# A change to a kernel

A Trainium2 kernel in Tile for eight cores. Each change is traced through the code before it is run; then its result is given, and at the end why.

## The inputs

From the reference program:

~~~python
kernel_name = 'mk_sandwich_d2_jaxref_r8_3f8e07'
~~~

The reference program's inputs, by name, type and shape, before any split over the cores:

~~~text
L0_attn_x: bfloat16 [1, 2048, 128]
L0_attn_w_qkv: bfloat16 [384, 128]
L0_attn_w_proj: bfloat16 [128, 128]
L0_attn_b_proj: bfloat16 [128]
L0_ffn_gate_w: bfloat16 [8, 128]
L0_ffn_expert_w: bfloat16 [8, 128, 128]
L1_attn_Wq: bfloat16 [128, 128]
L1_attn_bq: bfloat16 [128]
L1_attn_Wk: bfloat16 [128, 128]
L1_attn_bk: bfloat16 [128]
L1_attn_Wv: bfloat16 [128, 128]
L1_attn_bv: bfloat16 [128]
L1_attn_Wo: bfloat16 [128, 128]
L1_attn_bo: bfloat16 [128]
L1_ffn_w_router: bfloat16 [128, 8]
L1_ffn_w_gating: bfloat16 [128, 8]
L1_ffn_w_gate: bfloat16 [8, 128, 512]
L1_ffn_w_up: bfloat16 [8, 128, 512]
L1_ffn_w_down: bfloat16 [8, 512, 128]
~~~

## The kernel

This version passes the check below.

~~~python
import heapq
import numpy as np
import concourse.bass as bass
import concourse.tile as tile
from concourse import mybir
F32 = mybir.dt.float32
BF16 = mybir.dt.bfloat16
U32 = mybir.dt.uint32
I32 = mybir.dt.int32
ALU = mybir.AluOpType
ACTF = mybir.ActivationFunctionType
AX = mybir.AxisListType
GROUP = [list(range(8))]
EPS = 1e-5
SCALE = 8.0 ** -0.5
L_LO, L_HI = 1e-20, 1e30
CHUNKS = [(0, 128), (128, 64), (192, 64)]
BIG = 1e30
def input_shard_spec():
    return {}
def kernel(tc: tile.TileContext, ins: dict, outs: list) -> None:
    nc = tc.nc
    out = outs[0]
    full = {k: v[tuple(slice(None) for _ in v.shape)] for k, v in ins.items()}
    K(nc, tc, full, out).run()
def width(ap):
    n = 1
    for d in ap.shape[1:]:
        n *= d
    return n
def estimate(eng, op, args, kw):
    out = kw.get("out", args[0] if args else None)
    if out is None or not hasattr(out, "shape"):
        return 0.1
    n = width(out)
    if eng == "tensor":
        if op == "transpose":
            return out.shape[1] / 1200
        if kw["lhsT"].shape[0] <= 64 and kw["rhs"].shape[0] == 64:
            return 0.016 + n / 4000 if n <= 18 else 0.05 + n / 2000
        return 0.01 + n / 2000
    if eng == "scalar":
        return 0.055 + n / 1200
    if eng == "vector":
        if op in ("bn_stats", "tensor_reduce"):
            n = width(args[1])
        return 0.1 + n / 960 if op != "copy16" else 0.1
    if eng == "gpsimd":
        if kw.get("op") == ALU.pow:
            return 0.35 + 0.16 * n
        return 0.18 + n / (1000 if op == "memset" else 500)
    return 0.0
class Engine:
    def __init__(self, eng, name, sched):
        self.eng, self.name, self.sched = eng, name, sched
    def __getattr__(self, op):
        f = getattr(self.eng, op)
        if not callable(f) or op.startswith("remote") or op in ("partition_id", "dma_start"):
            return f
        def call(*args, **kw):
            self.sched.traced(self.name, estimate(self.name, op, args, kw))
            return f(*args, **kw)
        return call
class Core:
    def __init__(self, nc, sched):
        self.nc = nc
        for name in ("tensor", "vector", "scalar", "gpsimd"):
            setattr(self, name, Engine(getattr(nc, name), name, sched))
    def __getattr__(self, k):
        return getattr(self.nc, k)
class Threads:
    def __init__(self):
        self.heap, self.n, self.now, self.cur, self.last = [], 0, 0.0, 0.0, None
        self.low, self.lows, self.highs = False, set(), set()
        self.free = dict.fromkeys(("tensor", "vector", "scalar", "gpsimd"), 0.0)
    def traced(self, eng, cost):
        start = max(self.free[eng], self.cur + (0.15 if self.last not in (None, eng) else 0.0))
        self.cur = self.free[eng] = start + cost
        self.last = eng
    def fork(self):
        self.cur, self.last = self.now, None
    def spawn(self, gen, at=None, low=None):
        self.n += 1
        if low is not None:
            (self.lows if low else self.highs).add(self.n)
        heapq.heappush(self.heap, (self.now if at is None else at, self.n, gen))
    def run(self):
        while self.heap:
            self.now, n, gen = heapq.heappop(self.heap)
            if n in self.lows:
                due = min([t for t, m, _ in self.heap if m in self.highs], default=1e9)
                if due < self.now + 0.3:
                    heapq.heappush(self.heap, (due + 0.05, n, gen))
                    continue
            assert self.now < 1000
            self.fork()
            self.low = n in self.lows
            _a = self.nc.next_id()
            dt = next(gen, None)
            print('@@', gen.__name__, n, self.now, _a, self.nc.next_id(), ' '.join('%.2f' % v for v in self.free.values()), flush=True)
            if dt is None:
                continue
            if isinstance(dt, At):
                at = max(dt.t, self.now)
            elif dt == 0:
                at = self.now
            elif self.last is None:
                at = self.now + dt
            else:
                at = self.cur + (0.05 if self.last == "scalar" else 0.15)
            heapq.heappush(self.heap, (at, n, gen))
class At:
    def __init__(self, t):
        self.t = t
def drain(g):
    for _ in g:
        pass
class K:
    def __init__(self, nc, tc, ins, out):
        self.threads = Threads()
        self.nc, self.tc, self.ins, self.out = Core(nc, self.threads), tc, ins, out
        self.slots, self.banks, self.busy = [0.0, 0.0], [], 0
        self.exps = [0.0]
    def run(self):
        tc = self.tc
        with (
            tc.sbuf_pool(name="const", bufs=1) as self.cp,
            tc.sbuf_pool(name="work", bufs=2) as self.wp,
            tc.sbuf_pool(name="ptile", bufs=4) as self.pp,
            tc.psum_pool(name="ps_s", bufs=2) as self.ps_s,
            tc.psum_pool(name="ps_o", bufs=2) as self.ps_o,
            tc.psum_pool(name="ps_m", bufs=2) as self.ps_m,
        ):
            self.body()
    def m_tile(self, shape, dt=F32):
        return self.ps_m.tile(shape, dt, name="misc")
    def slot(self, shape, dt=F32):
        th = self.threads
        while True:
            n = sum(t <= th.now for t in self.slots)
            if n > (th.low and self.busy > 0):
                break
            yield At(min([th.now + 0.1] + [t for t in self.slots if t > th.now]))
        self.slots.pop(0)
        return self.m_tile(shape, dt)
    def bank(self):
        th = self.threads
        while True:
            for b in self.banks:
                if b[0] <= th.now:
                    self.banks.remove(b)
                    return b[1], b[1]
            if sum(t <= th.now for t in self.slots) > (th.low and self.busy > 0):
                self.slots.pop(0)
                return self.m_tile([128, 512])[:], None
            yield At(min([th.now + 0.1] + [t for t in self.slots if t > th.now]))
    def rel_bank(self, h):
        if h is None:
            self.rel()
        else:
            self.banks.append((self.threads.cur, h))
            self.banks.sort(key=lambda b: b[0])
    def rel(self):
        self.slots.append(self.threads.cur)
        self.slots.sort()
    def transpose_to(self, dst, src, eng=None):
        nc = self.nc
        n = src.shape[1]
        p = src.shape[0]
        t = self.m_tile([n, p], BF16)
        nc.tensor.transpose(t[:], src, self.ident[:p, :p])
        (eng or nc.vector).tensor_copy(dst, t[:])
    def rsqrt(self, v, name, eps=EPS):
        nc = self.nc
        p, n = v.shape[0], v.shape[1]
        r = self.wp.tile([128, n], F32, name=name)
        if eps is not None:
            ve = self.wp.tile([128, n], F32, name=name + "e")
            nc.gpsimd.tensor_scalar(ve[:p], v, eps, None, op0=ALU.add)
            v = ve[:p]
        nc.gpsimd.tensor_tensor(r[:p], v, self.mhalf[:p, 0:n], op=ALU.pow)
        return r
    def stats(self, src, tag):
        nc = self.nc
        p = src.shape[0]
        st = self.wp.tile([128, 6], F32, name="st" + tag)
        mv = self.wp.tile([128, 2], F32, name="mv" + tag)
        nc.vector.bn_stats(st[:p], src)
        nc.vector.bn_aggr(mv[:p], st[:p])
        return mv
    def col(self, name):
        return self.wp.tile([128, 1], F32, name=name)
    def cov2(self, a, b, tag):
        p = a.shape[0]
        junk = self.wp.tile([128, 128], F32, name="junk")
        c = self.col("cov" + tag)
        self.nc.vector.scalar_tensor_tensor(junk[:p], a, 2.0 / 128, b, op0=ALU.mult, op1=ALU.mult, accum_out=c[:p])
        return c
    def var_sum(self, va, ra, c2, vb, tag):
        nc = self.nc
        p = va.shape[0]
        t, v = self.col("vs" + tag), self.col("vt" + tag)
        nc.vector.tensor_scalar(t[:p], va, ra, c2, op0=ALU.mult, op1=ALU.add)
        nc.vector.tensor_scalar(v[:p], t[:p], ra, vb, op0=ALU.mult, op1=ALU.add)
        return v
    def body(self):
        nc, tc, ins, cp, wp = self.nc, self.tc, self.ins, self.cp, self.wp
        x = ins["L0_attn_x"]
        nc.scalar.preload_act_table_set("exp_and_others")
        xall = cp.tile([128, 16, 128], BF16, name="xall")
        xsrc = x[0].rearrange("(p t) c -> p t c", t=16)
        wqkv0 = cp.tile([128, 3, 128], BF16, name="wqkv0")
        groups = [(0, 2), (2, 2), (4, 4), (8, 4), (12, 4)]
        nc.sync.dma_start(out=xall[:, 0:2, :], in_=xsrc[:, 0:2, :])
        nc.sync.dma_start(out=wqkv0[:], in_=ins["L0_attn_w_qkv"].rearrange("(a p) c -> p a c", a=3))
        pid = nc.scalar.partition_id()
        xo = cp.tile([128, 2, 128], BF16, name="xo")
        xv = x[0].rearrange("(h i r) ch -> i h r ch", h=2, r=8)
        nc.scalar.dma_start(out=xo[:, 0, :], in_=xv[:, 0, bass.ds(pid, 1), :].rearrange("i r ch -> i (r ch)"))
        for t0, n in groups[1:]:
            nc.sync.dma_start(out=xall[:, t0:t0 + n, :], in_=xsrc[:, t0:t0 + n, :])
        nc.scalar.dma_start(out=xo[:, 1, :], in_=xv[:, 1, bass.ds(pid, 1), :].rearrange("i r ch -> i (r ch)"))
        tab = np.zeros((8, 128, 16), np.float32)
        kr, ki = np.divmod(np.arange(128), 16)
        for r in range(8):
            tab[r] = (8 * ki + kr)[:, None] <= (8 * np.arange(16) + r)[None, :]
        dtab = nc.inline_tensor(tab, name="dmask_tab")
        dm32 = cp.tile([128, 16], F32, name="dm32")
        nc.scalar.dma_start(out=dm32[:], in_=dtab[bass.ds(pid, 1), :, :])
        rtab = np.zeros((8, 128, 8), np.float32)
        for r in range(8):
            rtab[r] = np.where(np.arange(8) <= r, 0.0, -BIG)[None, :]
        rtab = nc.inline_tensor(rtab, name="rmask_tab")
        self.rm32 = cp.tile([128, 8], F32, name="rm32")
        nc.scalar.dma_start(out=self.rm32[:], in_=rtab[bass.ds(pid, 1), :, :])
        ones = cp.tile([128, 512], BF16, name="ones")
        nc.vector.memset(ones[:, 0:256], 1.0)
        nc.vector.memset(ones[:, 256:512], 1.0)
        self.ones = ones
        self.ident = cp.tile([128, 128], BF16, name="ident")
        nc.gpsimd.affine_select(out=self.ident[:], in_=ones[:, 0:128], pattern=[[-1, 128]], compare_op=ALU.is_equal,
                                fill=0.0, base=0, channel_multiplier=1)
        self.mhalf = cp.tile([128, 4], F32, name="mhalf")
        nc.vector.memset(self.mhalf[:], -0.5)
        hm8 = cp.tile([128, 16], BF16, name="hm8")
        nc.gpsimd.affine_select(out=hm8[:], in_=ones[:, 0:16], pattern=[[-8, 16]], compare_op=ALU.is_ge,
                                fill=0.0, base=0, channel_multiplier=1)
        nc.gpsimd.affine_select(out=hm8[:], in_=hm8[:], pattern=[[8, 16]], compare_op=ALU.is_ge,
                                fill=0.0, base=7, channel_multiplier=-1)
        nc.gpsimd.tensor_tensor(hm8[:, 0:8], hm8[:, 0:8], hm8[:, 8:16], op=ALU.add)
        hm = cp.tile([128, 8, 128], BF16, name="hmask")
        nc.scalar.copy(hm[:], hm8[:, 0:8].unsqueeze(2).broadcast_to([128, 8, 128]))
        self.hmask = hm
        def transposed(src, name, act=False):
            n = src.shape[0]
            t = yield from self.slot([128, n], BF16)
            nc.tensor.transpose(t[:], src, self.ident[:n, :n])
            yield 0.45
            d = cp.tile([128, n], BF16, name=name)
            (nc.scalar.copy if act else nc.vector.tensor_copy)(d[:], t[:])
            self.rel()
            self.wt[name] = d
            yield 0.15
        def layer(tag, **kw):
            return dict(tag=tag, kT=cp.tile([128, 2048], BF16, name=f"kT{tag}"),
                        v=cp.tile([128, 16, 16, 9], BF16, name=f"v{tag}"),
                        qm=[cp.tile([128, 8, n], BF16, name=f"qm{tag}{c}") for c, (_, n) in enumerate(CHUNKS)], **kw)
        L0 = self.L0 = layer("0", wqT="wqT0", wkT="wkT0", wvT="wvT0", kb=None, qb=None)
        L1 = self.L1 = layer("1", wqT="wqT1", wkT="wkT1", wvT="wvT1", kb=None, qb=None)
        self.wt = {}
        self.ready = {}
        nc.scalar.copy(L0["v"][:, :, :, 8:9], ones[:, 0:256].rearrange("p (a b c) -> p a b c", a=16, c=1))
        xoT = cp.tile([128, 2, 128], BF16, name="xoT")
        def own(h, cs):
            xn = wp.tile([128, 128], BF16, name="xn")
            mv = self.stats(xo[:, h, :], "q")
            r = self.rsqrt(mv[:, 1:2], "rsq")
            yield 1.4
            nc.vector.tensor_scalar(xn[:], xo[:, h, :], mv[:, 0:1], r[:], op0=ALU.subtract, op1=ALU.mult)
            yield 0.35
            t = yield from self.slot([128, 128], BF16)
            nc.tensor.transpose(t[:], xn[:], self.ident[:])
            yield 0.25
            nc.vector.tensor_copy(xoT[:, h, :], t[:])
            self.rel()
            yield 0.25
            for c in cs:
                t0, n = CHUNKS[c]
                yield from self.make_q(L0, xoT[:, h, t0 - 128 * h:t0 - 128 * h + n], c, pool=(h == 1))
        def group(t0, n, early):
            mv = wp.tile([128, 4, 2], F32, name="mvx")
            st = wp.tile([128, 4, 6], F32, name="stx")
            for i in range(n):
                nc.vector.bn_stats(st[:, i], xall[:, t0 + i, :])
            for i in range(n):
                nc.vector.bn_aggr(mv[:, i, :], st[:, i])
            r = self.rsqrt(mv[:, 0:n, 1], "rsx")
            yield 0.42 * n + 1.0
            xh = wp.tile([128, 4, 128], BF16, name="xh")
            for i in range(n):
                nc.vector.tensor_scalar(xh[:, i], xall[:, t0 + i, :], mv[:, i, 0:1], r[:, i:i + 1],
                                        op0=ALU.subtract, op1=ALU.mult)
            yield 0.22 * n + (0.15 if early else 0.5)
            tp = yield from self.slot([128, n, 128], BF16)
            for i in range(n):
                nc.tensor.transpose(tp[:, i, :], xh[:, i], self.ident[:])
            yield 0.08 * n + 0.2
            xT = wp.tile([128, 4, 128], BF16, name="xT")
            (nc.scalar.copy if early else nc.vector.tensor_copy)(xT[:, 0:n], tp[:])
            self.rel()
            yield 0.08 * n + (0.2 if early else 0.4)
            yield from self.make_kv(L0, xT[:, 0:n].rearrange("p a b -> p (a b)"), [xT[:, i, :] for i in range(n)],
                                    t0, early)
        def load_w(name, shape, src, eng=None):
            t = cp.tile(shape, BF16, name=name)
            (eng or nc.sync).dma_start(out=t[:], in_=src)
            return t
        xoc = [xo[:, 0, :]]
        for c in (1, 2):
            t = cp.tile([64, 128], BF16, name=f"xo{c}")
            nc.sync.dma_start(out=t[:], in_=xo[64 * c - 64:64 * c, 1, :])
            xoc.append(t[:])
        self.xo = xoc
        wp0 = load_w("wp0", [128, 128], ins["L0_attn_w_proj"])
        bp0 = load_w("bp0", [1, 128], ins["L0_attn_b_proj"].unsqueeze(0))
        gw = load_w("gw", [8, 128], ins["L0_ffn_gate_w"])
        w1 = {k: load_w("w1" + k, [128, 128], ins["L1_attn_W" + k]) for k in "qkvo"}
        ew = load_w("ew", [128, 8, 128], ins["L0_ffn_expert_w"].rearrange("e f h -> f e h"))
        bo = load_w("bo", [1, 128], ins["L1_attn_bo"].unsqueeze(0))
        bcol = {}
        for k in "qk":
            t = cp.tile([128, 1], BF16, name="bcol" + k)
            nc.sync.dma_start(out=t[:], in_=ins["L1_attn_b" + k].unsqueeze(1))
            bcol[k] = t
        bv = load_w("bv", [128, 1], ins["L1_attn_bv"].unsqueeze(1))
        wrg = cp.tile([128, 2, 8], BF16, name="wrg")
        nc.sync.dma_start(out=wrg[:, 0, :], in_=ins["L1_ffn_w_router"])
        nc.sync.dma_start(out=wrg[:, 1, :], in_=ins["L1_ffn_w_gating"])
        wg = load_w("wg", [128, 8, 512], ins["L1_ffn_w_gate"].rearrange("e h f -> h e f"))
        wu = load_w("wu", [128, 8, 512], ins["L1_ffn_w_up"].rearrange("e h f -> h e f"))
        wd = load_w("wd", [128, 8, 4, 128], ins["L1_ffn_w_down"].rearrange("e (t p) h -> p e t h", p=128))
        self.w = dict(bp0=bp0, wrg=wrg, wg=wg, wu=wu, wd=wd)
        def proj(src, name):
            while name not in self.perm:
                yield 0.3
            perm = self.perm[name]
            yield from transposed(src, name)
            r = {1: [self.wt[name]], 2: []}
            for a in range(2):
                d = cp.tile([64, 128], BF16, name=f"{name}h{a}")
                t = yield from self.slot([64, 128], BF16)
                nc.tensor.transpose(t[:], perm[:, a].rearrange("o p d -> o (p d)"), self.ident[:])
                yield 0.4
                nc.vector.tensor_copy(d[:], t[:])
                self.rel()
                yield 0.2
                r[2].append(d)
            self.wt[name] = r
        self.perm = {}
        def fills():
            self.rl = cp.tile([128, 6, 16], F32, name="rl")
            nc.gpsimd.memset(self.rl[:], 1.0)
            self.neg = cp.tile([128, 2], F32, name="neg")
            nc.gpsimd.memset(self.neg[:, 0:1], -1.0)
            nc.gpsimd.memset(self.neg[:, 1:2], -10.0)
            self.ident32 = cp.tile([128, 128], F32, name="ident32")
            nc.gpsimd.tensor_copy(self.ident32[:], self.ident[:])
            yield 1.0
            iota8 = cp.tile([128, 8], F32, name="iota8")
            nc.gpsimd.iota(iota8[:], pattern=[[1, 8]], base=0, channel_multiplier=0,
                           allow_small_or_imprecise_dtypes=True)
            self.iota8 = iota8
            self.pz = {}
            for n in (128, 64):
                for j in range(n // 16):
                    t = cp.tile([128, 16, n], BF16, name=f"pz{n}_{j}")
                    if j:
                        nc.gpsimd.memset(t[:, :, 0:16 * j], 0.0)
                        yield 0.4 * j
                    self.pz[n, j] = t
            nc.gpsimd.memset(L1["v"][:, :, :, 8:9], 1.0)
            yield 1.5
            self.dmask = cp.tile([128, 16], BF16, name="dmask")
            nc.gpsimd.tensor_copy(self.dmask[:], dm32[:])
            for k in "qk":
                t32 = cp.tile([128, 1], F32, name="bcol32" + k)
                nc.gpsimd.tensor_copy(t32[:], bcol[k][:])
                L1[k + "b"] = t32
            for k, src in (("wpT", wp0), ("woT", w1["o"])):
                perm = cp.tile([128, 2, 8, 8], BF16, name="perm" + k)
                nc.gpsimd.tensor_copy(perm[:], src[:].rearrange("o (p a d) -> o a p d", a=2, d=8))
                self.perm[k] = perm
        def prep():
            yield 0.5
            yield from proj(wp0[:], "wpT")
            yield from transposed(gw[:], "gwT")
            ewT = cp.tile([128, 8, 128], BF16, name="ewT")
            for e in range(0, 8, 4):
                t = yield from self.slot([128, 4, 128], BF16)
                for i in range(4):
                    nc.tensor.transpose(t[:, i, :], ew[:, e + i, :], self.ident[:])
                yield 0.7
                nc.vector.tensor_copy(ewT[:, e:e + 4, :], t[:])
                self.rel()
                yield 0.4
            self.wt["ewT"] = ewT
            yield from transposed(w1["q"][:], "wqT1")
            yield from transposed(w1["k"][:], "wkT1")
            yield from transposed(w1["v"][:], "wvT1")
            yield from proj(w1["o"][:], "woT")
            bps = yield from self.slot([1, 128])
            nc.tensor.matmul(bps[:], lhsT=bv[:], rhs=self.wt["woT"][1][0][:], start=True, stop=True)
            yield 0.4
            bo1 = cp.tile([1, 128], BF16, name="bo1")
            nc.vector.tensor_add(bo1[:], bps[:], bo[:])
            self.rel()
            self.w["bo1"] = bo1
        self.xoc, self.vxe, self.mx = [None] * 3, [None] * 3, [None] * 3
        def center(c):
            n = CHUNKS[c][1]
            st = wp.tile([128, 6], F32, name="sto")
            mv = cp.tile([128, 2], F32, name=f"mvo{c}")
            nc.vector.bn_stats(st[:n], xoc[c])
            nc.vector.bn_aggr(mv[:n], st[:n])
            yield 0.6
            xc = cp.tile([128, 128], F32, name=f"xoc{c}")
            nc.vector.tensor_scalar(xc[:n], xoc[c], mv[:n, 0:1], None, op0=ALU.subtract)
            ve = cp.tile([128, 1], F32, name=f"vxe{c}")
            nc.vector.tensor_scalar(ve[:n], mv[:n, 1:2], EPS, None, op0=ALU.add)
            self.xoc[c], self.vxe[c], self.mx[c] = xc, ve, mv[:n, 0:1]
            yield 0.4
        def chain(*gens):
            for g in gens:
                yield from g
        self.every = [cp.tile([128, 8, n], BF16, name=f"every{c}") for c, (_, n) in enumerate(CHUNKS)]
        self.x2 = [None] * 3
        E = mybir.EngineType
        with tc.manual_schedule(engines={E.PE, E.Activation, E.DVE, E.Pool}):
            th = self.threads; th.nc = nc
            th.spawn(chain(transposed(wqkv0[:, 1, :], "wkT0", True), transposed(wqkv0[:, 0, :], "wqT0", True),
                           transposed(wqkv0[:, 2, :], "wvT0", act=True)), 2.9)
            th.spawn(own(0, [0]), 3.7)
            for (t0, n), at in zip(groups, (2.4, 5.0, 8.5, 14.0, 20.0)):
                th.spawn(group(t0, n, t0 == 0), at)
            th.spawn(chain(own(1, [1, 2]), center(0), center(1), center(2)), 24.0)
            th.spawn(fills(), 6.0)
            th.spawn(prep(), 25.0)
            th.spawn(self.stream(), 5.0)
            th.run()
            rv = self.flag_value()
        with tc.If(rv > 0, preferred_fallthrough_block=False):
            self.safe()
    def safe(self):
        L0, L1 = self.L0, self.L1
        self.threads.now, self.slots = float("inf"), [0.0, 0.0]
        self.banks, self.threads.low = [], False
        self.causal_bias()
        for c in range(3):
            keys = [(k, None) for k in range(16)]
            drain(self.att(L0, c, keys, shift=self.true_max(L0, c, keys)))
            drain(self.mid(c))
        for c in range(3):
            drain(self.att(L1, c, self.keys1(c), shift=self.true_max(L1, c, self.keys1(c))))
            drain(self.tail(c))
    def keys1(self, c):
        t0, n = CHUNKS[c]
        return [(k, None) for k in range(t0 // 16)] + [(t0 // 16 + j, j) for j in range(n // 16)]
    def causal_bias(self):
        nc, cp = self.nc, self.cp
        st = cp.tile([128, 8, 8, 16], BF16, name="cb")
        eq = cp.tile([128, 8, 8, 16], BF16, name="cbe")
        nc.gpsimd.memset(st[:], 0.0)
        nc.gpsimd.affine_select(out=st[:], in_=st[:], pattern=[[-16, 8], [0, 8], [-1, 16]], compare_op=ALU.is_ge,
                                fill=-BIG, base=0, channel_multiplier=1)
        nc.gpsimd.memset(eq[:], 1.0)
        nc.gpsimd.affine_select(out=eq[:], in_=eq[:], pattern=[[-16, 8], [0, 8], [-1, 16]], compare_op=ALU.is_equal,
                                fill=0.0, base=0, channel_multiplier=1)
        for j in range(8):
            nc.vector.tensor_tensor(eq[:, j], eq[:, j], self.rm32[:].unsqueeze(2).broadcast_to([128, 8, 16]),
                                    op=ALU.mult)
            nc.vector.tensor_tensor(st[:, j], st[:, j], eq[:, j], op=ALU.add)
        self.cb = st
    def true_max(self, L, c, keys):
        nc, wp = self.nc, self.wp
        n = CHUNKS[c][1]
        nm = wp.tile([128, 16], F32, name="tm")
        nc.vector.memset(nm[:n], -BIG)
        for i in range(0, len(keys), 4):
            part = keys[i:i + 4]
            k0 = part[0][0]
            for h in range(16):
                p = slice(64 * (h // 8), 64 * (h // 8) + 64)
                s = self.m_tile([128, 4, 128])
                nc.tensor.matmul(s[:n].rearrange("p b k -> p (b k)"), lhsT=L["qm"][c][p, h % 8, :],
                                 rhs=L["kT"][p, 128 * k0:128 * k0 + 512], start=True, stop=True)
                src = s[:n]
                if part[0][1] is not None:
                    j0 = part[0][1]
                    sb = self.cp.tile([128, 4, 128], F32, name="tmb")
                    nc.vector.tensor_tensor(sb[:n], s[:n], self.cb[:n, j0:j0 + 4].rearrange("p j r i -> p j (r i)"),
                                            op=ALU.add)
                    src = sb[:n]
                m1 = wp.tile([128, 1], F32, name="tm1")
                nc.vector.tensor_reduce(m1[:n], src, axis=AX.XY, op=ALU.max)
                nc.vector.tensor_tensor(nm[:n, h:h + 1], nm[:n, h:h + 1], m1[:n], op=ALU.max)
        nb = wp.tile([128, 16], BF16, name="tmn")
        nc.vector.tensor_scalar(nb[:n], nm[:n], -1.0, None, op0=ALU.mult)
        t = self.m_tile([16, n], BF16)
        nc.tensor.transpose(t[:], nb[:n], self.ident[:n, :n])
        mT = wp.tile([16, n], BF16, name=f"tmT{n}")
        nc.vector.tensor_copy(mT[:], t[:])
        row = self.cp.tile([1, 16, n], BF16, name=f"tmrow{n}")
        for h in range(16):
            nc.sync.dma_start(out=row[:, h, :], in_=mT[h:h + 1, :])
        return row[:]
    def make_q(self, L, xT, c, pool=False):
        nc = self.nc
        n = CHUNKS[c][1]
        q = yield from self.slot([128, n])
        nc.tensor.matmul(q[:], lhsT=self.wt[L["wqT"]][:], rhs=xT, start=True, stop=True)
        yield 0.4
        qs = self.wp.tile([128, n], BF16, name=f"qs{n}")
        if L["qb"] is None:
            nc.vector.tensor_copy(qs[:], q[:])
        else:
            nc.vector.tensor_scalar(qs[:], q[:], L["qb"][:], None, op0=ALU.add)
        self.rel()
        if pool:
            yield 0.4
        (nc.gpsimd if pool else nc.vector).tensor_tensor(
            L["qm"][c][:], self.hmask[:, :, 0:n], qs[:].unsqueeze(1).broadcast_to([128, 8, n]), op=ALU.mult)
        self.ready["q", L["tag"], c] = self.threads.cur + 0.1
    def make_kv(self, L, kmov, vst, k0, early=False):
        nc = self.nc
        n = len(vst)
        k = yield from self.slot([128, 128 * n])
        nc.tensor.matmul(k[:], lhsT=self.wt[L["wkT"]][:], rhs=kmov, start=True, stop=True)
        yield 0.25 + 0.1 * n
        dst = L["kT"][:, 128 * k0:128 * (k0 + n)]
        if L["kb"] is None:
            (nc.scalar.copy if early else nc.vector.tensor_copy)(dst, k[:])
        else:
            nc.vector.tensor_scalar(dst, k[:], L["kb"][:], None, op0=ALU.add)
        self.rel()
        tk = self.threads.cur + 0.1
        yield 0
        v = yield from self.slot([128, n, 128])
        for i in range(n):
            nc.tensor.matmul(v[:, i, :], lhsT=vst[i], rhs=self.wt[L["wvT"]][:], start=True, stop=True)
        for b in range(n):
            self.ready["k", L["tag"], k0 + b] = tk
        yield 0.26 * n + 0.2
        self.rel()
        (nc.scalar.copy if early else nc.vector.tensor_copy)(L["v"][:, k0:k0 + n, :, 0:8], v[:].rearrange("p a (h d) -> p a h d", d=8))
    def kv_from(self, L, c):
        nc = self.nc
        t0, n = CHUNKS[c]
        J = n // 16
        eb = self.cp.tile([128, J, 8, 16], BF16, name=f"eb{n}")
        nc.vector.tensor_copy(eb[:].rearrange("p j r c -> p r j c"),
                              self.every[c][:].rearrange("p r (j c) -> p r j c", c=16))
        yield 0.5
        for g in range(J // 4):
            kmov = eb[:, 4 * g:4 * g + 4].rearrange("p j r c -> p (j r c)")
            vst = [eb[:, 4 * g + i].rearrange("p r c -> p (r c)") for i in range(4)]
            yield from self.make_kv(L, kmov, vst, t0 // 16 + 4 * g)
            yield 0.5
    def stream(self):
        L0, L1 = self.L0, self.L1
        full0 = [(k, None) for k in range(16)]
        pend = []
        for L, c in ((L0, 0), (L0, 1), (L0, 2), (L1, 0), (L1, 1), (L1, 2)):
            yield from self.att(L, c, full0 if L is L0 else self.keys1(c), pend)
        while pend:
            pend.pop(0)()
            yield 0
        for i in (-2, -1):
            t = self.ps_s.tile([128, 2, 512], F32, name="s")
            self.banks += [(self.exps[i], t[:, b, :]) for b in range(2)]
    def att(self, L, c, keys, pend=None, shift=None):
        nc = self.nc
        n = CHUNKS[c][1]
        qm = L["qm"][c]
        q = 128 // n
        nu = 2 // q
        hb = 8 // nu
        units = [(kb, j, u) for kb, j in keys for u in range(nu)]
        alone = pend is None
        if alone:
            pend = []
        box = []
        def pv(m, pt, kb, u):
            def go():
                if not box:
                    box.extend(self.ps_o.tile([128, 512], F32, name="o")[:, 0:144].rearrange(
                        "p (h d) -> p h d", d=9 * q) for _ in range(2))
                last = m == len(units) - 1
                for b in range(2):
                    for i in range(0, hb, q):
                        h = 8 * b + hb * u + i
                        for r in range(2):
                            p = slice(64 * r, 64 * r + 64)
                            nc.tensor.matmul(box[r][:, h // q, :],
                                             lhsT=pt[p, b, i:i + q, :].rearrange("p h q -> p (h q)"),
                                             rhs=L["v"][p, kb, h:h + q, :].rearrange("p h d -> p (h d)"),
                                             start=(m == 0 and b == 0 and i == 0),
                                             stop=(last and b == 1 and i + q == hb), skip_group_check=True)
                if last:
                    self.o = tuple(box)
                    if not alone:
                        self.threads.spawn(self.mid(c) if L is self.L0 else self.tail(c),
                                       self.threads.cur + 0.2, L is self.L1 and c < 2)
            return go
        mask, th = None, self.threads
        for m, (kb, j, u) in enumerate(units):
            while not alone:
                at = [self.ready.get(k) for k in (("q", L["tag"], c), ("k", L["tag"], kb))]
                if None not in at and max(at) <= th.now:
                    break
                yield At(th.now + 0.1 if None in at else max(at))
            s = self.ps_s.tile([128, 2, 512], F32, name="s")
            c0 = 16 * (j or 0)
            w = n - c0
            for b in range(2):
                p = slice(64 * b, 64 * b + 64)
                nc.tensor.matmul(s[:, b, 0:hb * w], lhsT=L["kT"][p, 128 * kb:128 * kb + 128],
                                 rhs=qm[p, hb * u:hb * u + hb, c0:n], start=True, stop=shift is None)
            if shift:
                for b in range(2):
                    nc.tensor.matmul(s[:, b, 0:hb * w], lhsT=self.ones[0:1, 0:128],
                                     rhs=shift[:, 8 * b + hb * u:8 * b + hb * u + hb, c0:n], start=False, stop=True)
            if mask:
                cur = th.cur, th.last
                th.fork()
                mask()
                mask = None
                th.cur, th.last = cur
            if j is None:
                pt = self.pp.tile([128, 1024], BF16, name="pt")
                nc.scalar.activation(pt[:], s[:].rearrange("p u n -> p (u n)"), ACTF.Exp, scale=SCALE)
                pt = pt[:].rearrange("p (b h q) -> p b h q", b=2, q=n)
            else:
                pt = self.pz[n, j][:].rearrange("p (b h) q -> p b h q", b=2)[:, :, hb * u:hb * u + hb, :]
                nc.scalar.activation(pt[:, :, :, c0:n], s[:, :, 0:hb * w].rearrange("p b (h w) -> p b h w", w=w),
                                     ACTF.Exp, scale=SCALE)
                def mask(pt=pt, c0=c0):
                    dg = pt[:, :, :, c0:c0 + 16]
                    nc.vector.tensor_tensor(
                        dg, dg, self.dmask[:].unsqueeze(1).unsqueeze(1).broadcast_to([128, 2, hb, 16]), op=ALU.mult)
                if m == len(units) - 1:
                    mask()
                    mask = None
            self.exps.append(th.cur)
            th.fork()
            pend.append(pv(m, pt, kb, u))
            while len(pend) > (2 if j is None else 3):
                pend.pop(0)()
            yield At(self.exps[-2])
        while alone and pend:
            pend.pop(0)()
    def attn_out(self, c, wname, brow, layer, box):
        nc, wp = self.nc, self.wp
        n = CHUNKS[c][1]
        o = self.o
        tag = f"{layer}"
        q = 128 // n
        H = 16 // q
        rl = self.rl[:, 3 * layer + c, 0:H]
        os = wp.tile([128, H, 9 * q], F32, name=f"os{n}" + tag)
        nc.vector.tensor_copy(os[:], o[0])
        nc.vector.tensor_tensor(os[:], os[:], o[1], op=ALU.add)
        on = wp.tile([128, H, 8], BF16, name=f"on{n}" + tag)
        for b in range(q):
            r = slice(b * n, b * n + n)
            nc.vector.reciprocal(rl[r], os[r, :, 9 * b + 8])
        for b in range(q):
            r = slice(b * n, b * n + n)
            nc.vector.tensor_tensor(on[r], os[r, :, 9 * b:9 * b + 8], rl[r].unsqueeze(2).broadcast_to([n, H, 8]),
                                    op=ALU.mult)
        if layer and c == 2 and self.threads.now < float("inf"):
            for i in range(2):
                t = self.ps_o.tile([128, 512], F32, name="o")
                self.banks.append((self.threads.cur + 0.1, t[:]))
        yield 1.3
        onT = wp.tile([8 * H, 128], BF16, name=f"onT{n}" + tag)
        t = yield from self.slot([8 * H, 128], BF16)
        nc.tensor.transpose(t[:], on[:].rearrange("p h d -> p (h d)"), self.ident[:])
        yield 0.35
        nc.vector.tensor_copy(onT[:], t[:])
        self.rel()
        yield 0.3
        y = yield from self.slot([n, 128])
        for b in range(q):
            nc.tensor.matmul(y[:], lhsT=onT[:, b * n:b * n + n], rhs=self.wt[wname][q][b][:], start=(b == 0), stop=False)
        nc.tensor.matmul(y[:], lhsT=self.ones[0:1, 0:n], rhs=brow[:], start=False, stop=True)
        box.append(y)
        yield 0.4
    def tp(self, dst, src):
        t = yield from self.slot([src.shape[1], src.shape[0]], BF16)
        self.nc.tensor.transpose(t[:], src, self.ident[:src.shape[0], :src.shape[0]])
        yield 0.35
        self.nc.vector.tensor_copy(dst, t[:])
        self.rel()
        yield 0.25
    def picks(self, wt, n, xT, tag, box):
        nc = self.nc
        xe = self.cp.tile([128, 8, n], BF16, name=f"xe{n}" + tag)
        step = 512 // n
        wbs = []
        for b in range(0, 8, step):
            wb = yield from self.slot([128, step, n])
            for e in range(step):
                nc.tensor.matmul(wb[:, e, :], lhsT=wt[:n, b + e:b + e + 1].broadcast_to([n, 128]),
                                 rhs=self.ident[:n, :n], start=True, stop=True)
            yield 0.6
            nc.vector.tensor_tensor(xe[:, b:b + step, :], wb[:], xT[:].unsqueeze(1).broadcast_to([128, step, n]),
                                    op=ALU.mult)
            self.rel()
        yield 0.7
        box.append(xe)
    def mid(self, c):
        nc, wp, tc = self.nc, self.wp, self.tc
        n = CHUNKS[c][1]
        self.busy += 1
        box = []
        yield from self.attn_out(c, "wpT", self.w["bp0"], 0, box)
        y = box.pop()
        mv = self.stats(y[:], "ma")
        r = self.rsqrt(mv[:n, 1:2], "rsma")
        c2 = self.cov2(y[:], self.xoc[c][:n], "ma")
        yield 1.4
        t = wp.tile([128, 128], F32, name="m_t0")
        nc.vector.tensor_scalar(t[:n], y[:], mv[:n, 0:1], r[:n], op0=ALU.subtract, op1=ALU.mult)
        self.rel()
        xb = wp.tile([128, 128], BF16, name="m_xb")
        nc.vector.tensor_tensor(xb[:n], t[:n], self.xoc[c][:n], op=ALU.add)
        yield 0.6
        xT = wp.tile([128, n], BF16, name=f"m_xT{n}")
        yield from self.tp(xT[:], xb[:n])
        gp = yield from self.slot([n, 8])
        nc.tensor.matmul(gp[:], lhsT=xT[:], rhs=self.wt["gwT"][:], start=True, stop=True)
        yield 0.3
        gs = wp.tile([128, 8], F32, name="gs")
        nc.vector.tensor_copy(gs[:n], gp[:])
        self.rel()
        mx = wp.tile([128, 8], F32, name="mx")
        nc.vector.max(mx[:n], gs[:n])
        ix = wp.tile([128, 8], U32, name="ix")
        nc.vector.max_index(ix[:n], mx[:n], gs[:n])
        ixf = wp.tile([128, 1], F32, name="ixf")
        nc.vector.tensor_copy(ixf[:n], ix[:n, 0:1])
        oh = wp.tile([128, 8], BF16, name="oh")
        nc.vector.tensor_scalar(oh[:n], self.iota8[:n], ixf[:n], None, op0=ALU.is_equal)
        yield 1.0
        xc = wp.tile([128, 128], F32, name="m_xc")
        nc.vector.tensor_tensor(xc[:n], t[:n], self.xoc[c][:n], op=ALU.add)
        v1 = self.var_sum(mv[:n, 1:2], r[:n], c2[:n], self.vxe[c][:n], "m1")
        w1 = self.col("w1")
        nc.vector.tensor_scalar(w1[:n], v1[:n], EPS, None, op0=ALU.mult)
        yield from self.picks(oh, n, xT, "m", box)
        xe = box.pop()
        z = yield from self.slot([n, 128])
        nc.tensor.matmul(z[:], lhsT=xT[:], rhs=self.ident[:], start=True, stop=False)
        for e in range(8):
            nc.tensor.matmul(z[:], lhsT=xe[:, e, :], rhs=self.wt["ewT"][:, e, :], start=False, stop=(e == 7))
        yield 1.0
        mz = self.stats(z[:], "mc")
        rc = self.rsqrt(mz[:n, 1:2], "rsmc", w1[:n])
        c2 = self.cov2(z[:], xc[:n], "mc")
        yield 1.4
        v2 = self.var_sum(mz[:n, 1:2], rc[:n], c2[:n], v1[:n], "m2")
        rd = self.rsqrt(v2[:n], "rsmd", None)
        t2 = wp.tile([128, 128], F32, name="m_t2")
        nc.vector.tensor_scalar(t2[:n], z[:], mz[:n, 0:1], rc[:n], op0=ALU.subtract, op1=ALU.mult)
        self.rel()
        x2 = self.cp.tile([128, 128], F32, name=f"x2{c}")
        nc.vector.tensor_add(x2[:n], t2[:n], xc[:n])
        v2k = self.cp.tile([128, 1], F32, name=f"v2{c}")
        nc.gpsimd.tensor_copy(v2k[:n], v2[:n])
        self.x2[c] = (x2, v2k)
        yield 1.3
        xh3 = wp.tile([128, 128], BF16, name="m_xh3")
        nc.vector.tensor_scalar(xh3[:n], x2[:n], rd[:n], None, op0=ALU.mult)
        yield 0.3
        x3T = wp.tile([128, n], BF16, name=f"x3T{n}")
        yield from self.tp(x3T[:], xh3[:n])
        self.gather(self.every[c], x3T, "R p f -> S p R f")
        at = self.threads.now + 1.7
        yield from self.make_q(self.L1, x3T[:], c)
        yield At(at)
        yield from self.kv_from(self.L1, c)
        self.busy -= 1
    def gather(self, every, mine, pat):
        tc = self.tc
        with tc.collective(replica_groups=GROUP, shared_outs=[every[:]], sems=1) as cc:
            (recv,) = cc.sems
            inc = cc.remote_dma_broadcast_einops(every[:], mine[:], remote_sem=recv, repeat=pat)
            cc.wait_inc(recv, inc, acquire=[every[:]])
    def flag(self):
        nc, cp = self.nc, self.cp
        le = cp.tile([128, 96], F32, name="le")
        good = cp.tile([128, 96], F32, name="good")
        rl = self.rl[:].rearrange("p a b -> p (a b)")
        nc.vector.tensor_scalar(le[:], rl, 1.0 / L_LO, None, op0=ALU.is_le)
        nc.vector.scalar_tensor_tensor(good[:], rl, 1.0 / L_HI, le[:], op0=ALU.is_ge, op1=ALU.mult)
        f = cp.tile([128, 1], F32, name="flag1")
        nc.vector.tensor_reduce(f[:], good[:], axis=AX.X, op=ALU.min)
        self.flag8 = cp.tile([128, 8, 1], F32, name="flag8")
        self.gather(self.flag8, f, "R p f -> S p R f")
    def flag_value(self):
        nc, cp = self.nc, self.cp
        mn = cp.tile([128, 1], F32, name="flagm")
        nc.vector.tensor_reduce(mn[:], self.flag8[:].rearrange("p r f -> p (r f)"), axis=AX.X, op=ALU.min)
        bd = cp.tile([128, 1], BF16, name="flagb")
        nc.vector.tensor_scalar(bd[:], mn[:], 0.5, None, op0=ALU.is_lt)
        cnt = self.m_tile([1, 1])
        nc.tensor.matmul(cnt[:], lhsT=bd[:], rhs=self.ones[:, 0:1], start=True, stop=True)
        fl = cp.tile([1, 1], I32, name="flagi")
        nc.vector.tensor_copy(fl[:], cnt[:])
        return nc.values_load(fl[:], min_val=0, max_val=128)
    def tail(self, c):
        nc, wp, w = self.nc, self.wp, self.w
        n = CHUNKS[c][1]
        end = c == 2
        self.busy += end
        x2, v2 = self.x2[c]
        box = []
        yield from self.attn_out(c, "woT", w["bo1"], 1, box)
        y = box.pop()
        mv = self.stats(y[:], "ta")
        r = self.rsqrt(mv[:n, 1:2], "rsta")
        c2 = self.cov2(y[:], x2[:n], "ta")
        yield 1.4
        v3 = self.var_sum(mv[:n, 1:2], r[:n], c2[:n], v2[:n], "t3")
        rb = self.rsqrt(v3[:n], "rstb", None)
        t = wp.tile([128, 128], F32, name="t_t0")
        nc.vector.tensor_scalar(t[:n], y[:], mv[:n, 0:1], r[:n], op0=ALU.subtract, op1=ALU.mult)
        self.rel()
        x3 = wp.tile([128, 128], F32, name="t_x3")
        nc.vector.tensor_add(x3[:n], t[:n], x2[:n])
        if end:
            self.flag()
        yield 1.3
        xh = wp.tile([128, 128], BF16, name="t_xh")
        nc.vector.tensor_scalar(xh[:n], x3[:n], rb[:n], None, op0=ALU.mult)
        yield 0.3
        xT = wp.tile([128, n], BF16, name=f"t_xT{n}")
        yield from self.tp(xT[:], xh[:n])
        x3m = self.cp.tile([128, 128], F32, name=f"t_x3m{c}")
        nc.gpsimd.tensor_scalar(x3m[:n], x3[:n], self.mx[c], None, op0=ALU.add)
        rp = yield from self.slot([n, 2, 8])
        nc.tensor.matmul(rp[:].rearrange("p a e -> p (a e)"), lhsT=xT[:], rhs=w["wrg"][:], start=True, stop=True)
        st = dict(cw=None, acc=None, left=8, xe=None, done=0)
        nw = 3 if end else 2
        for i in range(nw):
            if self.threads.now < float("inf"):
                self.threads.spawn(self.expert(c, i, range(i, 8, nw), xT, st), self.threads.cur + 0.1, not end)
        yield 0.3
        nm = wp.tile([128, 2], F32, name="nm")
        nc.vector.tensor_reduce(nm[:n], rp[:], axis=AX.X, op=ALU.max)
        nms = wp.tile([128, 2], F32, name="nms")
        nc.vector.tensor_tensor(nms[:n], nm[:n], self.neg[:n], op=ALU.mult)
        yield 0.4
        er = wp.tile([128, 2, 8], F32, name="er")
        ss = wp.tile([128, 2], F32, name="ss")
        for i, sc in ((0, 1.0), (1, 10.0)):
            nc.scalar.activation(er[:n, i, :], rp[:, i, :], ACTF.Exp, bias=nms[:n, i:i + 1], scale=sc,
                                 accum_out=ss[:n, i:i + 1])
        self.rel()
        yield 0.1
        cw = wp.tile([128, 8], F32, name=f"cw{c}")
        cs, sp, den, w3 = self.col("cs"), self.col("sp"), self.col("den"), self.col(f"w3{c}")
        if c:
            cwb = wp.tile([128, 8], BF16, name="cwb")
            nc.vector.tensor_tensor(cwb[:n], er[:n, 0, :], er[:n, 1, :], op=ALU.mult)
        nc.vector.scalar_tensor_tensor(cw[:n], er[:n, 0, :], 1.0, er[:n, 1, :], op0=ALU.mult, op1=ALU.mult,
                                       accum_out=cs[:n])
        nc.vector.tensor_scalar(sp[:n], ss[:n, 0:1], ss[:n, 1:2], 1e-9, op0=ALU.mult, op1=ALU.mult)
        nc.vector.tensor_add(den[:n], cs[:n], sp[:n])
        nc.vector.tensor_scalar(w3[:n], den[:n], den[:n], 4 * EPS, op0=ALU.mult, op1=ALU.mult)
        st["cw"] = cw
        if c:
            yield 0.1
            yield from self.picks(cwb, n, xT, "t", box)
            st["xe"] = box.pop()
        if self.threads.now == float("inf"):
            for i in range(nw):
                yield from self.expert(c, i, range(i, 8, nw), xT, st)
        while st["left"]:
            yield 0.1
        yield At(st["end"] + 0.1)
        acc = st["acc"]
        if c:
            y32 = wp.tile([128, n], F32, name="y32")
            nc.vector.tensor_copy(y32[:], acc)
            self.rel_bank(st["bank"])
            yield 0.2
            acc, h = yield from self.bank()
            acc = acc[:n, 0:128]
            nc.tensor.transpose(acc, y32[:], self.ident32[:])
            yield 0.2
        ma = self.stats(acc, "tc")
        r = self.rsqrt(ma[:n, 1:2], "rstc", w3[:n])
        yield 1.4
        t2 = wp.tile([128, 128], F32, name="t_t2")
        nc.vector.tensor_scalar(t2[:n], acc, ma[:n, 0:1], r[:n], op0=ALU.subtract, op1=ALU.mult)
        if c:
            self.rel_bank(h)
        fin = wp.tile([n, 128], BF16, name=f"fin{n}")
        nc.vector.tensor_add(fin[:], t2[:n], x3m[:n])
        yield 0.3
        eo = self.cp.tile([n, 8, 128], BF16, name=f"eo{c}")
        self.gather(eo, fin, "R p f -> S p R f")
        ov = self.out[:, :, :][0].rearrange("(i r) ch -> i (r ch)", r=8)
        t0 = CHUNKS[c][0]
        nc.sync.dma_start(out=ov[t0:t0 + n], in_=eo[:].rearrange("p r c -> p (r c)"))
    def expert(self, c, w, mine, xT, st):
        nc, cp, W = self.nc, self.cp, self.w
        n = CHUNKS[c][1]
        per = 256 // n
        tag = f"{c}{w}"
        for e in mine:
            hts = []
            for f0 in range(0, 4, per):
                gu, h = yield from self.bank()
                gu = gu.rearrange("p (a b) -> p a b", a=2)
                for i in range(per):
                    nc.tensor.matmul(gu[:, 0, n * i:n * i + n], lhsT=W["wg"][:, e, 128 * (f0 + i):128 * (f0 + i) + 128],
                                     rhs=xT[:], start=True, stop=True)
                while c and st["xe"] is None:
                    yield 0.1
                for i in range(per):
                    nc.tensor.matmul(gu[:, 1, n * i:n * i + n], lhsT=W["wu"][:, e, 128 * (f0 + i):128 * (f0 + i) + 128],
                                     rhs=st["xe"][:, e, :] if c else xT[:], start=True, stop=True)
                yield 0.1
                th = cp.tile([128, 256], BF16, name="th" + tag)
                nc.scalar.activation(th[:], gu[:, 0, :], ACTF.Tanh, scale=0.5)
                u = gu[:, 1, :]
                if c:
                    us = cp.tile([128, 256], BF16, name="us" + tag)
                    nc.scalar.copy(us[:], u)
                    u = us[:]
                yield 0.1
                gg = cp.tile([128, 256], BF16, name="gg" + tag)
                nc.vector.scalar_tensor_tensor(gg[:], th[:], 1.0, gu[:, 0, :], op0=ALU.add, op1=ALU.mult)
                hT = cp.tile([128, 256], BF16, name=f"hT{f0}" + tag)
                if c:
                    self.rel_bank(h)
                (nc.gpsimd if c == 1 else nc.vector).tensor_tensor(hT[:], gg[:], u, op=ALU.mult)
                if not c:
                    self.rel_bank(h)
                hts += [hT[:, n * i:n * i + n] for i in range(per)]
                yield 0.1
            if c:
                if st["acc"] is None:
                    st["acc"], st["bank"] = yield from self.bank()
                    st["acc"] = st["acc"][:, 0:n]
                for f in range(4):
                    st["done"] += 1
                    nc.tensor.matmul(st["acc"], lhsT=W["wd"][:, e, f, :], rhs=hts[f], start=(st["done"] == 1),
                                     stop=(st["done"] == 32))
                st["left"] -= 1
                st["end"] = self.threads.cur
                yield 0
                continue
            ye, h = yield from self.bank()
            ye = ye[:n, 0:128]
            for f in range(4):
                nc.tensor.matmul(ye, lhsT=hts[f], rhs=W["wd"][:, e, f, :], start=(f == 0), stop=(f == 3))
            yield 0.1
            while st["cw"] is None:
                yield 0.1
            cw = st["cw"]
            acc = self.wp.tile([128, 128], F32, name=f"t_acc{c}")
            if st["acc"] is None:
                nc.vector.tensor_scalar(acc[:n], ye, cw[:n, e:e + 1], None, op0=ALU.mult)
            else:
                nc.vector.scalar_tensor_tensor(acc[:n], ye, cw[:n, e:e + 1], st["acc"], op0=ALU.mult, op1=ALU.add)
            st["acc"] = acc[:n]
            self.rel_bank(h)
            st["left"] -= 1
            st["end"] = self.threads.cur
~~~

## The check

Each version is built for the chip and then run in the instruction-level simulator with its race detector on. The run must end, and the outputs must be finite and agree with the reference within bounds. A version can fail by a data race, a semaphore race, a deadlock, NaN or inf, wrong values, a read of memory that it has not written, or a refusal by the build. The simulator fills memory that was never written with NaN and refuses most reads of bytes that still belong to an earlier tile. Tile gives a tile its slot at its first write; tiles of one tag take their slots in the order in which the code first writes them, while other ready work may be reordered; a deadlock over slots is found when the kernel is built. The race detector takes semaphore waits and drains, with what follows from them, as order. Queue order serves between TensorE's matmuls and transposes, except in the row-tile case below; on another engine it does not order a compute instruction's write after an earlier compute instruction's read, whatever the distance. It also counts as data races, when nothing orders them, two engines on one PSUM bank and 32-partition quadrant, reads included; two matmuls from different row tiles of one tiling mode into one bank and quadrant; and two Pool instructions in which different Q7 cores both read or both write the same 16 partitions, the cores being counted from each operand's start partition. A wait on an engine's compute instruction covers its earlier compute instructions. Most reads of SBUF or PSUM bytes last written under another tensor's name are refused, padding included.

## Change 1, to the kernel above

~~~diff
--- before.py
+++ after.py
@@ -72,6 +72,7 @@
     def __init__(self):
         self.heap, self.n, self.now, self.cur, self.last = [], 0, 0.0, 0.0, None
         self.low, self.lows, self.highs = False, set(), set()
+        self.waits = {}
         self.free = dict.fromkeys(("tensor", "vector", "scalar", "gpsimd"), 0.0)
     def traced(self, eng, cost):
         start = max(self.free[eng], self.cur + (0.15 if self.last not in (None, eng) else 0.0))
@@ -89,9 +90,11 @@
             self.now, n, gen = heapq.heappop(self.heap)
             if n in self.lows:
                 due = min([t for t, m, _ in self.heap if m in self.highs], default=1e9)
-                if due < self.now + 0.3:
+                if due < self.now + 0.3 and self.waits.get(n, 0) < 3:
+                    self.waits[n] = self.waits.get(n, 0) + 1
                     heapq.heappush(self.heap, (due + 0.05, n, gen))
                     continue
+                self.waits[n] = 0
             assert self.now < 1000
             self.fork()
             self.low = n in self.lows
@@ -851,10 +854,10 @@
         rp = yield from self.slot([n, 2, 8])
         nc.tensor.matmul(rp[:].rearrange("p a e -> p (a e)"), lhsT=xT[:], rhs=w["wrg"][:], start=True, stop=True)
         st = dict(cw=None, acc=None, left=8, xe=None, done=0)
-        nw = 3 if end else 2
+        nw = 3 if c else 2
         for i in range(nw):
             if self.threads.now < float("inf"):
-                self.threads.spawn(self.expert(c, i, range(i, 8, nw), xT, st), self.threads.cur + 0.1, not end)
+                self.threads.spawn(self.expert(c, i, range(i, 8, nw), xT, st), self.threads.cur + 0.1, None if c else True)
         yield 0.3
         nm = wp.tile([128, 2], F32, name="nm")
         nc.vector.tensor_reduce(nm[:n], rp[:], axis=AX.X, op=ALU.max)
@@ -881,7 +884,7 @@
         st["cw"] = cw
         if c:
             yield 0.1
-            yield from self.picks(cwb, n, xT, "t", box)
+            yield from self.picks(cwb, n, xT, f"t{c}", box)
             st["xe"] = box.pop()
         if self.threads.now == float("inf"):
             for i in range(nw):
@@ -922,13 +925,15 @@
         for e in mine:
             hts = []
             for f0 in range(0, 4, per):
+                while c and st["xe"] is None and len(self.banks) < 3:
+                    yield 0.2
                 gu, h = yield from self.bank()
                 gu = gu.rearrange("p (a b) -> p a b", a=2)
                 for i in range(per):
                     nc.tensor.matmul(gu[:, 0, n * i:n * i + n], lhsT=W["wg"][:, e, 128 * (f0 + i):128 * (f0 + i) + 128],
                                      rhs=xT[:], start=True, stop=True)
                 while c and st["xe"] is None:
-                    yield 0.1
+                    yield 0.2
                 for i in range(per):
                     nc.tensor.matmul(gu[:, 1, n * i:n * i + n], lhsT=W["wu"][:, e, 128 * (f0 + i):128 * (f0 + i) + 128],
                                      rhs=st["xe"][:, e, :] if c else xT[:], start=True, stop=True)
~~~

### Trace

1. The diff, in order.
 - `self.waits = {}`: a host-side dictionary.
 - `run`: a low generator is deferred at most three times in a row, then its counter returns to 0.
 - `tail`: `nw` goes from 2 to 3 for c=1. Experts of c=1 and c=2 are spawned with `None`, so they are in neither `lows` nor `highs`. New tags are `th12`, `us12`, `gg12`, `hT012`.
 - `picks` tag: `xe64t` splits into `xe64t1` and `xe64t2`.
 - `expert`: before `self.bank()`, a spin while `xe` is None and fewer than 3 entries are in `self.banks`; the poll after the gate matmuls becomes 0.2.

2. Does the counter break the heap? A deferred entry is pushed at `due + 0.05`, and `due` is the time of an entry still in the heap, so it is not behind `now`. After three deferrals the generator runs. `At` uses `max(dt.t, self.now)`. Time stays monotone. Tails 0 and 1, which are low, run no later relative to their due time, so `self.o` gains no extra time in which to be overwritten before `attn_out` takes it.

3. Do three workers cover c=1? `range(0,8,3)` is 0,3,6; `range(1,8,3)` is 1,4,7; `range(2,8,3)` is 2,5. That is eight experts, so `left` goes 8 to 0. n=64 gives `per` = 4, so `f0` is only 0 and each expert makes 4 down matmuls. `done` reaches 32 at the last one: one start and one stop. All write `st["acc"]`, an AP in a bank that no other group uses while it is held, so no other start flag clears it. These matmuls share one row tile, where queue order serves.

4. Are the new tiles written before being read? ACT writes `th12` whole from `gu[:, 0, :]` (four 64-column matmuls, 256 columns). ACT copies `u` into `us12`. DVE writes `gg12`, then Pool writes `hT012` from `gg12` and `us12`. Pool sees SBUF only, which the Trainium skill requires, and all three operands start at partition 0. Names: c=0 makes `hT000`, `hT200`, `hT001`, `hT201`, so none collides.

5. Reuse of the worker's tiles: on a worker's next expert, `th12` waits for the earlier `gg` read and `hT012` for four PE matmuls already issued earlier. No instruction waits on a later one of its own engine.

6. Space. Growth is four 512-byte tiles plus one `xe` of 8·64·2 = 1024, so 3072 bytes. The total is worth adding. Const to `hm`: 8864. Layers: 8192 + 9216 + 8192 = 25600, making 34464. Transposed weights 3104, making 37568. Loaded weights and own rows 29824, making 67392. Fills, with 40960 of `pz`, 42528, making 109920. `ewT`, centers and `every` 8128, making 118048. `eb` 3072, `xe` 4096, `x2`/`v2` 1632, flag 928, `x3m` 1536, `eo` 6144, making 135456. Experts 14336, making 149792. Safe path 12288, making 162080. `pt` 8192, making 170272. The work pool is about 16.1 KB twice, so about 203 KB in all. Growth takes it to about 206 KB against about 212,800 bytes (about 208 KiB, the skill's SBUF page). It fits, by about 7 KB.

7. Can c=1 experts, no longer low, starve `tail(1)` of a slot? `picks` needs an entry of `self.slots`, of which there are two. A worker that took a slot and waited for `xe` would hold it. The guard reads `len(self.banks) < 3`; `banks` is empty until `stream` ends and adds 4. While (L1, 2) streams its 16 units, c=1 workers therefore spin holding nothing. c=0 workers hold a slot at most until `cw`, and tail 0 needs no further slot between `rp` and `cw`. So `xe64t1` gets its slot.

8. And after the guard opens? With 4 banks one worker takes one (3 left), a second takes one (2 left), the rest spin. Six banks exist once tail 2 adds the two `o` banks. Taking a ready bank leaves both slots to `picks`. Could `bank()` fall through to a slot, because every listed bank has `b[0] > now`? That needs three or more banks all in the future, twice over, to lock both slots before `xe`. The four `s` banks carry the times of the last Exp instructions, which lie microseconds behind when tail 2 spawns its workers. A single slot lost this way still leaves one, unless c=1's accumulator holds it; that accumulator depends only on c=1 workers, whose `xe` is ready. Possible on paper, improbable on the timeline.

9. Accumulators: a c=1 worker releases `gu` before asking for the accumulator bank, so no worker holds `gu` while waiting for another. acc1 in a slot leaves the other slot for `gu`; acc2 comes after the stream has supplied banks.

10. Do shared work tags with `bufs=2` meet a third live tile? `t_xT64`, `y32`, `cwb`, `fin64` serve only c=1 and c=2. `mvtc`, `rstc`, `t_t2` serve three tails, the first two live about 1.4 µs each; a same-engine cycle on DVE would need all three tails in that window. Tail 2 starts a whole chunk later, so two at most is expected.

11. Does splitting `xe64t` remove an order something used? The old shared slot only made c=2's multiply wait for c=1's last read. Separate bytes need no such wait. Up matmuls read `st["xe"]` of their own `st`, set after all of `picks`' writes.

12. Safe path: `now` is inf, `banks` is empty, no worker is spawned, and `xe` is set before `yield from self.expert`, so the guard is false. acc plus one `gu` use the two slots. The three `range`s again cover 8.

13. Weighing: the riskiest new access is a worker holding PSUM while waiting for `xe`; `len(self.banks) < 3` with two slots kept aside closes it save for unlikely timing. Space and naming hold. The forecast is a pass, with a residue for a scheduling deadlock.

Verdict before the run: it passes the check (chance of passing: 82 in 100).

### Result

The version passed the check.

## Why change 1 passed

A near version deadlocked:

~~~text
concourse.bass_interp.DeadlockException: Deadlock detected!
Tile xe64t_5629 (needed by I-5708, InstTensorTensor from kernel.py::62) is waiting for a slot of tag 'xe64t' (without tag= or offset=, a tile's tag is its name) of pool 'const' (bufs=1); all of that tag's slots are held by xe64t_5561.
If the tiles on a line above must be live at the same time, raise bufs= for their tag or give some of them another tag.
Core 0, ins I-5756, InstTensorScalarPtr from kernel.py::62 deadlocked waiting for instruction I-5708, InstTensorTensor from kernel.py::62 to start in instruction I-5756
[cut]
~~~

From that version to this one:

~~~diff
--- before.py
+++ after.py
@@ -885,5 +885,5 @@
         if c:
             yield 0.1
-            yield from self.picks(cwb, n, xT, "t", box)
+            yield from self.picks(cwb, n, xT, f"t{c}", box)
             st["xe"] = box.pop()
         if self.threads.now == float("inf"):
~~~

The place most likely to break is the `xe` tile of `picks`, in the one-buffer pool `const`. Its tag is its name, `f"xe{n}" + tag`, and chunks 1 and 2 both have n = 64. With the tag `"t"` both tails would use `xe64t`, so the second tile gets its slot only after every up matmul that reads the first.

The change lets the c=1 experts run as ordinary generators (`None if c else True`) and makes them spin while `xe` is None and `len(self.banks) < 3`. This changes how their code and tail 2's steps interleave, and c=2's `picks` multiply can stand in DVE order ahead of c=1 expert work that must come first.

The near version shows this. `xe64t_5629`, needed by an InstTensorTensor (likely `picks`' multiply), waits for the slot held by `xe64t_5561`, and I-5756, an InstTensorScalarPtr (likely an expert's `gg` step), waits for I-5708 to start. The remaining link, that the readers of `xe64t_5561` need work at or behind I-5756, is likely; the printed part of the message does not show it.

`f"t{c}"` gives `xe64t1` and `xe64t2`, a slot each, so neither multiply waits for the other tail's readers.

On a chip. No chip run of this version is shown, and a pass in the simulator leaves that open.

The trace in hindsight. The forecast was right, but the place where the near version broke was not named as a risk. Step 11 treated the tag split only as the loss of an order; the split removes a slot wait that deadlocks. Step 13's "riskiest new access is a worker holding PSUM while waiting for `xe`" leaves the tag out: the near version, with that guard, deadlocked on `xe64t`. Step 5's "No instruction waits on a later one of its own engine" was claimed from the worker's own tiles; with the shared tag, DVE's I-5708 likely did so.

Step 6's growth recounts: four tiles of 512 bytes plus 1024 make 3072; the build found space. Steps 8 and 10 rested on estimated timing. The pass settles their deadlock doubts for this schedule.

To carry over. When a change alters how two generators interleave, check every one-buffer tag both of them write: if, under `manual_schedule`, the second tile's first write can be emitted on its engine ahead of work that the first tile's last readers need, raise `bufs=` for that tag or give each its own tag.
